# A change to a kernel

A Trainium2 kernel in raw Bass. Each change is traced through the code before it is run; then its result is given, and at the end why.

## The inputs

From the reference program:

~~~python
kernel_name = 'mk_seq_preln_d2_jaxref_r8_4f5690'
~~~

The reference program's inputs, by name, type and shape:

~~~text
L0_attn_x: float32 [4, 512, 256]
L0_attn_Wq: float32 [256, 256]
L0_attn_bq: float32 [256]
L0_attn_Wk: float32 [256, 256]
L0_attn_bk: float32 [256]
L0_attn_Wv: float32 [256, 256]
L0_attn_bv: float32 [256]
L0_attn_Wo: float32 [256, 256]
L0_attn_bo: float32 [256]
L0_ffn_router_w: float32 [256, 64]
L0_ffn_router_bias: float32 [64]
L0_ffn_wg: float32 [64, 256, 64]
L0_ffn_wu: float32 [64, 256, 64]
L0_ffn_wd: float32 [64, 64, 256]
L0_ffn_swg: float32 [2, 256, 256]
L0_ffn_swu: float32 [2, 256, 256]
L0_ffn_swd: float32 [2, 256, 256]
L1_attn_gamma: float32 [256]
L1_attn_beta: float32 [256]
L1_attn_W1: float32 [128, 256]
L1_attn_b1: float32 [128]
L1_attn_W2: float32 [64, 128]
L1_attn_b2: float32 [64]
L1_attn_W3: float32 [1, 64]
L1_attn_b3: float32 [1]
L1_attn_Wqkv: float32 [192, 256]
L1_attn_bqkv: float32 [192]
L1_attn_Wout: float32 [256, 64]
L1_attn_bout: float32 [256]
L1_ffn_weight: float32 [256, 256]
L1_ffn_scale_weight: float32 [256]
L1_ffn_bias: float32 [256]
~~~

## The kernel

This version passes the check below. Parts that the changes do not touch are left out, as marked.

~~~python
from collections import namedtuple
from contextlib import ExitStack
import concourse.bass as bass
from concourse import mybir
F32 = mybir.dt.float32
BF16 = mybir.dt.bfloat16
I32 = mybir.dt.int32
U32 = mybir.dt.uint32
ALU = mybir.AluOpType
ACT = mybir.ActivationFunctionType
AX = mybir.AxisListType
P = 128
B, S, D = 4, 512, 256
N = B * S
TB = S // P
TILES = N // P
C = D // P
EPS = 1e-5
HEADS0, HD0 = 4, 64
EXPERTS, FE, TOPK = 64, 64, 4
# ... lines 21 to 23 left out
GONE = -3.0e38
class Tally:
    def __init__(self, t=0, per=0, start=0):
        self.base, self.n = t * per + start, 0
    def up(self):
        self.n += 1
        return 1
    def now(self):
        return self.base + self.n
def chunked(ap):
    return ap.rearrange("(p c) n -> p c n", c=C)
def column(ap):
    return ap.rearrange("(p a) -> p a", a=1)
def everyone(ap):
    return ap.partition_broadcast(P)
FirstWeights = namedtuple("FirstWeights", "wq wk wv wo bq bk bv bo")
# ... lines 40 to 43 left out
class Kernel:
    def __init__(self, nc, ctx, ins, out):
        self.nc, self.ctx, self.i, self.out = nc, ctx, ins, out
    def sem(self, name):
        return self.ctx.enter_context(self.nc.semaphore(name))
class Statistics:
    def __init__(self, k, tag, local):
        def sb(name, shape):
            return local.enter_context(k.nc.sbuf_tensor(tag + name, shape, F32))
        self.tile_done, self.step, self.root = k.sem(tag + "_tile_done"), k.sem(tag + "_step"), k.sem(tag + "_root")
        self.stats = sb("stats", [P, TILES, 6])
# ... lines 55 to 92 stand in the diff
    i, W = k.i, k.w0
    with ExitStack() as local:
        s = Statistics(k, "ln0", local)
        block = local.enter_context(nc.Block())
        @block.sync
        def _(sp):
            for b in range(B):
                sp.dma_start(k.x[:, b * TB:b * TB + TB, :],
                             k.i["L0_attn_x"].rearrange("b (t p) d -> b p t d", p=P)[b]).then_inc(x_in[b], 16)
            for dst, name in ((W.wq, "Wq"), (W.wk, "Wk"), (W.wv, "Wv")):
                sp.dma_start(dst[:, :, :], chunked(i["L0_attn_" + name])).then_inc(k.w0_loaded, 16)
            sp.dma_start(W.wo[:, :, :], i["L0_attn_Wo"].rearrange("(c p) n -> p c n", p=P)).then_inc(k.w0_loaded, 16)
            for m in range(2):
                sp.dma_start(W.bq[:, m:m + 1], column(i["L0_attn_bq"][m * P:(m + 1) * P])).then_inc(k.w0_loaded, 16)
                sp.dma_start(W.bk[:, m:m + 1], column(i["L0_attn_bk"][m * P:(m + 1) * P])).then_inc(k.w0_loaded, 16)
            sp.dma_start(W.bv[:, :], everyone(i["L0_attn_bv"])).then_inc(k.w0_loaded, 16)
            sp.dma_start(W.bo[:, :], everyone(i["L0_attn_bo"])).then_inc(k.w0_loaded, 16)
        @block.vector
        def _(ve):
            for t in range(TILES):
                ve.wait_ge(x_in[t // TB], 16)
                ve.bn_stats(s.stats[:, t, :], k.x[:, t, :]).then_inc(s.tile_done, 1)
            finish_statistics(ve, k, s)
        @block.scalar
        def _(act):
            take_root(act, s)
        @block.gpsimd
        def _(pool):
            pool.memset(k.blank[:, :], 0.0).then_inc(k.blanked, 1)
            pool.memset(k.ident[:, :], 0.0).then_inc(ident_step, 1)
            pool.wait_ge(ident_step, 1)
            pool.affine_select(out=k.ident[:, :], in_=k.ident[:, :], compare_op=ALU.not_equal, fill=1.0, base=0,
                               pattern=[[-1, P]], channel_multiplier=1).then_inc(ident_step, 1)
            pool.wait_ge(ident_step, 2)
# ... lines 127 to 131 left out
def transpose_features(pe, k, psum, rows, i, c):
    picked = rows[:, i, :].rearrange("p (f c) -> p f c", c=C)[:, :, c]
    return pe.transpose(psum[:, i * P:(i + 1) * P], picked, k.ident[:, :])
def first_attention(k):
    nc = k.nc
    UNITS = HEADS0 * TB
    LAG = 3
    WSLOTS = LAG + 1
    END = B * UNITS
    LAST = END + 2 * TB + LAG
    normed, scored, peak, exped, inverse, weighted, turned, turned_kept = (k.sem("a0_" + n) for n in (
        "normed", "scored", "peak", "exped", "inverse", "weighted", "turned", "turned_kept"))
    mixed, mixed_kept, out_step, halved = (k.sem("a0_" + n) for n in ("mixed", "mixed_kept", "out_step", "halved"))
    filled, taken = ([k.sem(f"a0_{n}{r}") for r in range(2)] for n in ("filled", "taken"))
# ... lines 146 to 148 left out
    def piece(slot):
        b, u = divmod(slot, UNITS)
        kind, m = WINDOW.get(u, (None, 0))
        of = b - 1 if kind == "out" else b + 1
        return (kind, of, m) if kind and 0 <= of < B else None
    order = [(kind, 0, m) for kind, m in FIRST] + [p for s in range(END + UNITS) if (p := piece(s))]
    use_of = {p: (n % 2, n // 2) for n, p in enumerate(order)}
# ... lines 156 to 162 stand in the diff
        qk = sb("qk", [P, 2, 4, S])
        v = sb("v", [P, 2, TB, D])
        negpeak, total, inv = (sb(n, [P, END]) for n in ("negpeak", "total", "inv"))
        w = sb("w", [P, WSLOTS, S])
        wt = sb("wt", [P, 4, TB, S])
        ft = sb("ft", [P, 2, S])
        tmp = sb("tmp", [P, 2, S])
        scores = local.enter_context(nc.psum_tensor("a0scores", [P, 3, 512], F32))
        turn = local.enter_context(nc.psum_tensor("a0turn", [P, 2, 512], F32))
        mix = local.enter_context(nc.psum_tensor("a0mix", [P, 512], F32))
        prod = local.enter_context(nc.psum_tensor("a0prod", [P, 2, 512], F32))
        block = local.enter_context(nc.Block())
        W = k.w0
# ... lines 176 to 179 left out
        def mixes(slot):
            pair, j = divmod(slot - LAG - 2 * TB, 2 * TB)
            return (pair, j) if j < TB and 0 <= pair < 2 * B else None
        @block.sync
# ... lines 184 to 189 stand in the diff
            sp.dma_start(R.wv[:, :], wqkv[P:P + KW, :]).then_inc(k.raw_loaded, 16)
            sp.dma_start(R.wout[:, :, :], i["L1_attn_Wout"].rearrange("(o p) n -> p o n", p=P)).then_inc(k.raw_loaded, 16)
            sp.dma_start(R.wf[:, :, :], i["L1_ffn_weight"].rearrange("(o p) n -> p o n", p=P)).then_inc(k.raw_loaded, 16)
# ... lines 193 to 198 left out
            sp.dma_start(M.bqkv[:, :], everyone(i["L1_attn_bqkv"])).then_inc(k.small_loaded, 16)
            for z in range(2):
                half = slice(z * KW, (z + 1) * KW)
                sp.dma_start(M.w3[half, :], i["L1_attn_W3"].rearrange("o (g a) -> (o g) a", a=1)).then_inc(k.small_loaded, 16)
                sp.dma_start(M.b2[half, :], column(i["L1_attn_b2"])).then_inc(k.small_loaded, 16)
            sp.dma_start(M.b3[:, :], everyone(i["L1_attn_b3"])).then_inc(k.small_loaded, 16)
            sp.dma_start(M.bout[:, :], everyone(i["L1_attn_bout"])).then_inc(k.small_loaded, 16)
            sp.dma_start(M.bias[:, :], everyone(i["L1_ffn_bias"])).then_inc(k.small_loaded, 16)
# ... lines 207 to 209 left out
            for w in range(WIPES):
                sp.dma_start(slots[:, w, :, :], k.blank[:, :].unsqueeze(1).broadcast_to([P, part, 512])).then_inc(
                    k.slots_wiped, 16)
        def normalise_rows(ve, b):
            for j in range(TB):
# ... lines 215 to 217 left out
                ve.tensor_scalar(rows[:, j, :], k.x[:, t, :], k.mean[:, t:t + 1], k.rstd[:, t:t + 1],
                                 ALU.subtract, ALU.mult).then_inc(normed, 1)
        def weigh(ve, u):
            ve.wait_ge(exped, u + 1)
            ve.reciprocal(inv[:, u:u + 1], total[:, u:u + 1]).then_inc(inverse, 1)
# ... lines 223 to 225 left out
        def take_on_vector(ve, p):
# ... lines 227 to 232 left out
            if kind == "v":
                if b >= 2:
                    ve.wait_ge(mixed, 2 * (b - 2) + 2)
                ve.tensor_tensor(v[:, b % 2, 2 * h:2 * h + 2, :], src,
                                 W.bv[:, :].unsqueeze(1).broadcast_to([P, 2, D]), ALU.add).then_inc(taken[bank], 1)
            else:
# ... lines 239 to 241 left out
                ve.tensor_tensor(tmp[:, h, :].rearrange("p (t n) -> p t n", t=2), src,
                                 W.bo[:, :].unsqueeze(1).broadcast_to([P, 2, D]), ALU.add).then_inc(taken[bank], 1)
# ... lines 244 to 247 left out
                for t in range(b * TB + 2 * h, b * TB + 2 * h + 2):
                    ve.bn_stats(stat.stats[:, t, :], k.x[:, t, :]).then_inc(stat.tile_done, 1)
        @block.vector
        def _(ve):
            ve.wait_ge(k.w0_loaded, k.W0_LOADED)
            ve.tensor_scalar(half_bq[:, :], W.bq[:, :], 0.5, None, ALU.mult).then_inc(halved, 1)
# ... lines 254 to 257 left out
            for s in range(LAST):
                if s < END:
                    ve.wait_ge(scored, s + 1)
                    ve.tensor_reduce(negpeak[:, s:s + 1], scores[:, s % 3, :], AX.X, ALU.max,
                                     negate=True).then_inc(peak, 1)
                if 0 < s <= END:
                    weigh(ve, s - 1)
                if piece(s):
                    take_on_vector(ve, piece(s))
# ... lines 267 to 273 stand in the diff
                return
            bank, use = use_of[p]
            act.wait_ge(filled[bank], use + 1)
            if kind == "x":
# ... lines 278 to 280 left out
                act.activation(xt[:, m, :], prod[:, bank, :], ACT.Copy).then_inc(taken[bank], 1)
            else:
# ... lines 283 to 287 left out
                else:
                    act.activation(qk[:, b % 2, m, :], prod[:, bank, :], ACT.Identity,
                                   bias=W.bk[:, m - 2:m - 1]).then_inc(taken[bank], 1)
        @block.scalar
        def _(act):
# ... lines 293 to 296 left out
            for s in range(LAST):
                if 0 <= s - LAG < END:
                    u = s - LAG
                    h, q = unit(u)
                    act.wait_ge(turned, u + 1)
                    if h >= 4:
                        act.wait_ge(mixed, h // 2 - 1)
                    act.activation(wt[:, h % 4, :, q * P:(q + 1) * P],
                                   turn[:, u % 2, :].rearrange("p (j s) -> p j s", j=TB), ACT.Copy).then_inc(turned_kept, 1)
                if s < END:
                    act.wait_ge(peak, s + 1)
                    if s >= WSLOTS:
                        act.wait_ge(turned, s - WSLOTS + 1)
                    act.activation(w[:, s % WSLOTS, :], scores[:, s % 3, :], ACT.Exp, bias=negpeak[:, s:s + 1],
# ... lines 311 to 313 left out
                if mixes(s) and mixes(s)[1] == TB - 1:
                    pair = mixes(s)[0]
                    act.wait_ge(mixed, pair + 1)
                    if pair >= 2:
# ... lines 318 to 324 stand in the diff
            if use:
                pe.wait_ge(taken[bank], use)
            out = prod[:, bank, :]
# ... lines 328 to 330 left out
            if kind == "x":
                pe.wait_ge(normed, b * TB + TB)
                for j in range(TB):
                    mm = transpose_features(pe, k, out, rows, j, m)
# ... lines 335 to 355 left out
        def _(pe):
# ... lines 357 to 359 left out
            for s in range(LAST):
                if s < END and s % 2 == 0:
# ... lines 362 to 369 left out
                    for e in range(2):
                        half = slice(e * HD0, (e + 1) * HD0)
                        pe.matmul(scores[:, (s + e) % 3, :], qk[half, b % 2, h // 2, q * P:(q + 1) * P],
                                  qk[half, b % 2, 2 + h // 2, :], start=True, stop=True).then_inc(scored, 1)
                if 0 <= s - LAG < END:
# ... lines 375 to 381 left out
                    mm.then_inc(turned, 1)
# ... lines 383 to 402 left out
PAIRS = -(-(N * TOPK // P + EXPERTS - 1) // 2)
SLOTS_X = PAIRS * 2 * P
RING = 4
HELD = 20
ROWS = 8
SHARED_TILES = SHARED // P
# ... lines 409 to 415 stand in the diff
    step, counted = k.sem("e_step"), k.sem("e_counted")
    owners_kept, placed, scattered = k.sem("e_owners_kept"), k.sem("e_placed"), k.sem("e_scattered")
    gate_done, gated, hidden, down_done, added = (k.sem("e_" + n) for n in (
        "gate_done", "gated", "hidden", "down_done", "added"))
    rows_in = [k.sem(f"e_rows_in{r}") for r in range(ROWS)]
    weights_in, down_in = [k.sem(f"e_weights_in{r}") for r in range(HELD)], [k.sem(f"e_down_in{r}") for r in range(ROWS)]
    p_turned, p_kept, p_up, p_out = (k.sem("e_p_" + n) for n in ("turned", "kept", "up", "out"))
    stored = k.slots_stored
    PAD = EXPERTS + 8
# ... lines 425 to 432 stand in the diff
        before, thresholds, order = sb("before", [P, P]), sb("thresholds", [EXPERTS, TILES]), sb("order", [EXPERTS, P])
        ones = sb("ones", [P, TILES])
        ones_row = sb("ones_row", [EXPERTS, P])
        logit = sb("logit", [P, TILES, EXPERTS])
        ranked = sb("ranked", [P, TILES, PAD])
        best, cap = sb("best", [P, TILES, 8]), sb("cap", [P, 8])
        negpeak, picked, inv = sb("negpeak", [P, TILES]), sb("picked", [P, TILES]), sb("inv", [P, TILES])
        share = sb("share", [P, TILES, EXPERTS])
        chosen = sb("chosen", [P, TILES, EXPERTS])
        seen = sb("seen", [P, TILES + 1, EXPERTS])
        over, tiles_of = sb("over", [EXPERTS, TILES]), sb("tiles_of", [EXPERTS, 1])
        tiles_wide, begun = sb("tiles_wide", [EXPERTS, P]), sb("begun", [EXPERTS, P])
        owner, lane, down_rows = sb("owner", [1, P], I32), sb("lane", [P, 1]), sb("down_rows", [P, PAIRS], I32)
        base = sb("base", [P, EXPERTS])
        place = sb("place", [P, TILES, EXPERTS])
        top = sb("top", [P, TILES, 8])
        slot, weight = k.slot, k.weight
        match = sb("match", [P, TILES, EXPERTS])
        sg, hid = sb("sg", [P, 2, S]), sb("hid", [P, 2, S])
        xin = sb("xin", [P, ROWS, 2, D])
        wd = sb("wd", [P, HELD, D])
        yout = sb("yout", [P, RING, 2, D])
        wgu = sb("wgu", [P, HELD, 2, 2, C, FE])
        pxt = sb("pxt", [P, 2, 2, C, P])
        psg, phid = sb("psg", [P, 2, P]), sb("phid", [P, 2, P])
        bank = local.enter_context(nc.psum_tensor("ebank", [P, 8, 512], F32))
        xs, ys = k.slot_rows, k.slot_out
        block = local.enter_context(nc.Block())
        SHARED_BANKS, SHARED_OUT = ((0, 1), (2, 3)), 6
        TURN_BANKS, GATE_BANKS, OUT_BANKS = (0, 1), (2, 3), (slice(4, 6), slice(6, 8))
        LOGITS, ROUTE, OWNER = 6, 4, 5
        rank_at = bank[:, ROUTE, 0:EXPERTS]
        count_at = bank[0:EXPERTS, ROUTE, 64:64 + TILES]
        first_at = bank[:, ROUTE, 128:128 + EXPERTS]
        begun_at = bank[0:EXPERTS, ROUTE, 192:192 + P]
# ... lines 468 to 475 stand in the diff
            for h in range(SHARED_TILES):
                s, q = divmod(h, 2)
                sp.dma_start(swg[:, h, :, :], sgr[:, s, q, :, :]).then_inc(shared_in, 16)
                sp.dma_start(swu[:, h, :, :], sur[:, s, q, :, :]).then_inc(shared_in, 16)
                sp.dma_start(swd[:, h, :], sdr[h * P:(h + 1) * P, :]).then_inc(shared_in, 16)
# ... lines 481 to 495 left out
        def _(pool):
            pool.memset(before[:, :], 1.0).then_inc(made, 1)
            pool.memset(ones[:, :], 1.0).then_inc(made, 1)
            pool.memset(ones_row[:, :], 1.0).then_inc(made, 1)
            pool.memset(cap[:, 0:TOPK], -GONE).then_inc(made, 1)
            pool.memset(cap[:, TOPK:8], GONE).then_inc(made, 1)
            pool.memset(seen[:, 0, :], 0.0).then_inc(made, 1)
            pool.iota(thresholds[:, :], [[P, TILES]], base=0, channel_multiplier=0,
                      allow_small_or_imprecise_dtypes=True).then_inc(made, 1)
            pool.iota(order[:, :], [[1, P]], base=0, channel_multiplier=0,
                      allow_small_or_imprecise_dtypes=True).then_inc(made, 1)
            pool.iota(lane[:, :], [[1, 1]], base=-FE, channel_multiplier=1,
                      allow_small_or_imprecise_dtypes=True).then_inc(made, 1)
            pool.wait_ge(made, 9)
            pool.iota(lane[FE:P, :], [[1, 1]], base=-FE, channel_multiplier=1,
                      allow_small_or_imprecise_dtypes=True).then_inc(made, 1)
# ... lines 512 to 521 stand in the diff
                        in_=rows[:, t, :], in_offset=None).then_inc(scattered, 16)
            down_table = i["L0_ffn_wd"].rearrange("e f d -> (e f) d")
            pool.wait_ge(owners_kept, 3)
# ... lines 525 to 535 left out
            pool.wait_ge(scattered, 16 * TILES * TOPK)
            for m in range(ROWS):
                rows_of(m)
            for m in range(ROWS, PAIRS + 2):
                if m < PAIRS:
                    rows_of(m)
# ... lines 542 to 572 stand in the diff
            ve.wait_ge(step, n.now())
            ve.tensor_reduce(tiles_of[:, :], over[:, :], AX.X, ALU.add).then_inc(step, n.up())
            ve.wait_ge(step, n.now())
            ve.tensor_copy(tiles_wide[:, :], tiles_of[:, :].broadcast_to([EXPERTS, P])).then_inc(step, n.up())
            WIDE = n.now()
            ve.wait_ge(counted, 2)
            ve.tensor_scalar(base[:, :], first_at, float(P), 1.0, ALU.mult, ALU.add).then_inc(step, n.up())
            ve.tensor_tensor(begun[:, :], order[:, :], begun_at, ALU.is_ge).then_inc(step, n.up())
            BEGUN = n.now()
# ... lines 582 to 602 stand in the diff
            if part == 0:
                ve.wait_ge(exped, TILES)
                ve.tensor_tensor(share[:, :, :], share[:, :, :], chosen[:, :, :], ALU.mult).then_inc(step, n.up())
                ve.wait_ge(step, n.now())
                ve.tensor_reduce(picked[:, :], share[:, :, :], AX.X, ALU.add).then_inc(step, n.up())
                ve.wait_ge(step, n.now())
                ve.reciprocal(inv[:, :], picked[:, :]).then_inc(step, n.up())
                ve.wait_ge(step, n.now())
                ve.tensor_tensor(share[:, :, :], share[:, :, :], inv[:, :].unsqueeze(2).broadcast_to(wide),
# ... lines 612 to 615 left out
            ve.tensor_tensor(match[:, :, :], place[:, :, :], top[:, :, j:j + 1].broadcast_to(wide),
                             ALU.is_equal).then_inc(step, n.up())
# ... lines 618 to 620 left out
            ve.tensor_reduce(weight[:, :, j], match[:, :, :], AX.X, ALU.add).then_inc(step, n.up())
            if j == TOPK - 1:
                ve.wait_ge(step, n.now())
        def add_shared(ve, b):
            ve.wait_ge(down_done, (b + 1) * SHARED_TILES)
            for z in range(2):
                x = k.x[:, b * TB + 2 * z:b * TB + 2 * z + 2, :].rearrange("p t d -> p (t d)")
# ... lines 628 to 634 stand in the diff
            for u in range(UNITS0):
                b, h = divmod(u, SHARED_TILES)
                gate, up = SHARED_BANKS[u % 2]
# ... lines 638 to 647 left out
            for m in range(PAIRS + 1):
# ... lines 649 to 654 left out
                if m:
                    a = m - 1
                    ve.wait_ge(down_done, UNITS0 + a + 1)
                    if a >= RING:
                        ve.wait_ge(stored[a % RING], 16 * (a // RING))
# ... lines 660 to 670 stand in the diff
                act.wait_ge(gate_done, 2 * u + 1)
                if u >= 2:
                    act.wait_ge(hidden, u - 1)
                act.activation(sg[:, u % 2, :], bank[:, SHARED_BANKS[u % 2][0], :], ACT.Silu).then_inc(gated, 1)
            for m in range(PAIRS + 2):
                if m < PAIRS:
# ... lines 677 to 679 left out
                    act.activation(pxt[:, m % 2, :, :, :].rearrange("p e c t -> p (e c t)"),
                                   bank[:, TURN_BANKS[m % 2], :], ACT.Copy).then_inc(p_kept, 1)
# ... lines 682 to 692 left out
        def shared_in_part(pe, u):
            b, h = divmod(u, SHARED_TILES)
            gate, up = SHARED_BANKS[u % 2]
            if u >= 2:
                pe.wait_ge(hidden, u - 1)
            for w, dst in ((swg, gate), (swu, up)):
                for c in range(C):
                    mm = pe.matmul(bank[:, dst, :], w[:, h, c, :], xt[:, c, b * S:(b + 1) * S],
                                   start=c == 0, stop=c == C - 1)
                mm.then_inc(gate_done, 1)
        def shared_out_part(pe, u):
# ... lines 704 to 706 left out
                pe.wait_ge(added, 2 * b)
            for j in range(TB):
                mm = pe.matmul(bank[:, SHARED_OUT + j // 2, (j % 2) * D:(j % 2) * D + D], hid[:, u % 2, j * P:(j + 1) * P],
# ... lines 710 to 715 stand in the diff
                pe.wait_ge(p_kept, m - 1)
            for e in range(2):
                for c in range(C):
# ... lines 719 to 734 left out
        def down_pair(pe, m):
# ... lines 736 to 741 left out
            for e in range(2):
                half = slice(e * FE, (e + 1) * FE)
                mm = pe.matmul(bank[:, OUT_BANKS[m % 2], 0:D][:, e, :], phid[half, m % 2, :], wd[half, r, :],
                               start=True, stop=True)
# ... lines 746 to 771 stand in the diff
            pe.wait_ge(step, WIDE_AT)
            pe.matmul(first_at, tiles_wide[:, :], before[0:EXPERTS, 0:EXPERTS], start=True, stop=True)
# ... lines 774 to 779 stand in the diff
                shared_out_part(pe, u - 1)
            shared_out_part(pe, UNITS0 - 1)
            pe.wait_ge(added, 2 * B)
            pe.wait_ge(owners_kept, 3)
            turn_pair(pe, 0)
            for m in range(PAIRS + 1):
                if m + 1 < PAIRS:
                    turn_pair(pe, m + 1)
                if m < PAIRS:
# ... lines 789 to 795 stand in the diff
ROUNDS = -(-KEEP // 8)
def set_network_up(k, pool):
    bands, top, offdiag = k.network
    made, set_up = k.sem("s_made"), k.network_set_up
    pool.memset(bands[:, :], 0.0).then_inc(made, 1)
    pool.memset(top[:, :], 1.0).then_inc(made, 1)
    pool.memset(offdiag[:, :], 1.0).then_inc(made, 1)
    pool.wait_ge(made, 3)
    pool.affine_select(out=offdiag[:, :], in_=offdiag[:, :], compare_op=ALU.not_equal, fill=0.0, base=0,
                       pattern=[[-1, P]], channel_multiplier=1).then_inc(made, 1)
    pool.affine_select(out=top[:, 0:1], in_=top[:, 0:1], compare_op=ALU.is_ge, fill=0.0, base=KW - 1,
                       pattern=[[0, 1]], channel_multiplier=-1).then_inc(made, 1)
    pool.affine_select(out=top[:, 1:2], in_=top[:, 1:2], compare_op=ALU.is_ge, fill=0.0, base=-KW,
                       pattern=[[0, 1]], channel_multiplier=1).then_inc(made, 1)
    pool.wait_ge(made, 6)
# ... lines 811 to 815 left out
GROUPS = (range(0, 4), range(4, 8), range(8, 12), range(12, 15), range(15, 16))
# ... lines 817 to 819 left out
def pairwise_attention(k):
    nc = k.nc
    R = 4
    END = TILES * STEPS
# ... lines 824 to 833 left out
    on_vector, on_scalar, products, hidden, summed, sim_out = (k.sem("s_" + n) for n in (
        "on_vector", "on_scalar", "products", "hidden", "summed", "sim_out"))
    search, attend, exped, placed = (k.sem("s_" + n) for n in ("search", "attend", "exped", "placed"))
    combined, joined, rooted, steps = (k.sem("s_" + n) for n in ("combined", "joined", "rooted", "steps"))
    scaled, weights_turned, weights_ready, ordered = (k.sem("s_" + n) for n in (
        "scaled", "weights_turned", "weights_ready", "ordered"))
    normed, updated, turned, xt_ready, h_done, h_ready, qkv_done, qkv_ready = (k.sem("s_" + n) for n in (
        "normed", "updated", "turned", "xt_ready", "h_done", "h_ready", "qkv_done", "qkv_ready"))
    kv_stored = [k.sem(f"s_kv_stored{r}") for r in range(2)]
    ao_turned, ao_kept, out_done, closing, closed, rows_kept, x_turned, x_kept, finished, evicted = (k.sem("t_" + n) for n in (
        "ao_turned", "ao_kept", "out_done", "closing", "closed", "rows_kept", "x_turned", "x_kept", "finished", "evicted"))
    stored, halves = [k.sem(f"t_stored{z}") for z in range(2)], k.sem("t_halves")
    fetched = [k.sem(f"s_fetched{r}") for r in range(BACK)]
    gathered = [[k.sem(f"s_gathered{z}_{r}") for r in range(ROUNDS)] for z in range(2)]
    with ExitStack() as local:
        def sb(name, shape, dt=F32):
            return local.enter_context(nc.sbuf_tensor("s" + name, shape, dt))
# ... lines 851 to 855 left out
        best = k.raw.wqk[:, 0:16].rearrange("p (z n) -> p z n", z=2)
# ... lines 857 to 863 left out
        beside = local.enter_context(nc.psum_tensor("sbeside", [P, 3 * 512], F32))
# ... lines 865 to 870 left out
        rows = spare[:, 4096:5120].rearrange("p (t d) -> p t d", t=TB)
        xt = spare[:, 5120:6144].rearrange("p (c s) -> p c s", c=C)
        bias = spare[:, 6144:6144 + 3 * KW]
# ... lines 874 to 876 left out
        stats = k.blank[:, 0:96].rearrange("p (t n) -> p t n", n=6)
        half, spread, var, gain, shift = (k.blank[:, a:a + TB] for a in (96, 100, 104, 108, 112))
        under, std, r0, r1, roots = (k.blank[:, a:a + 2 * TB] for a in (116, 124, 132, 140, 148))
# ... lines 880 to 907 left out
        def rows_done(split, t, h):
            turn, part = divmod(t, len(split))
# ... lines 910 to 969 left out
        def spread_of(ve, b):
            own_tiles = slice(b * TB, (b + 1) * TB)
            mean = k.mean[:, own_tiles]
# ... lines 973 to 1024 left out
        def take_qkv(ve, b):
# ... lines 1026 to 1029 left out
            made = beside[:, 512:1536].rearrange("p (a n) -> p a n", a=2)[:, :, 0:6 * KW].rearrange("p a (t n) -> p a t n", t=2)
# ... lines 1031 to 1087 left out
        def add_dims(ve, n, z, after=WEIGHED):
# ... lines 1089 to 1103 left out
        def weigh_values(ve, n, d):
            half = slice(d * HEADS1, (d + 1) * HEADS1)
            ve.tensor_tensor(by_key(prod[:, 0:NEAR, half, :]), twos(n, KW + half.start, 0, NEAR), by_key(near),
                             ALU.mult).then_inc(attend, 1)
        def weigh_last_values(ve, n):
            both = lambda a: a.rearrange("p t e (d h) -> p t e d h", d=HD1)
# ... lines 1110 to 1157 left out
        def spread_out(ve, g):
            tiles, w = GROUPS[g], slice(0, len(GROUPS[g]))
# ... lines 1160 to 1166 left out
            ve.tensor_tensor(c["mean"], own_stats[:, :, 1], own_stats[:, :, 4], ALU.add).then_inc(closing, n.up())
            ve.tensor_tensor(c["half"], own_stats[:, :, 1], own_stats[:, :, 4], ALU.subtract).then_inc(closing, n.up())
            ve.tensor_tensor(c["spread"], own_stats[:, :, 2], own_stats[:, :, 5], ALU.add).then_inc(closing, n.up())
            ve.wait_ge(closing, n.now())
            ve.tensor_scalar(c["mean"], c["mean"], 0.5, None, ALU.mult).then_inc(closing, n.up())
            ve.scalar_tensor_tensor(out=c["half"], in0=c["half"], scalar=0.25, in1=c["half"], op0=ALU.mult,
                                    op1=ALU.mult).then_inc(closing, n.up())
            ve.tensor_scalar(c["spread"], c["spread"], 1.0 / D, EPS, ALU.mult, ALU.add).then_inc(closing, n.up())
            ve.wait_ge(closing, n.now())
            ve.tensor_tensor(c["var"], c["half"], c["spread"], ALU.add).then_inc(closing, n.up())
# ... lines 1177 to 1184 left out
            ve.tensor_tensor(c["r1"], c["r0"], c["r0"], ALU.mult).then_inc(closing, n.up())
            ve.wait_ge(closing, n.now())
            ve.tensor_tensor(c["r1"], c["r1"], c["var"], ALU.mult).then_inc(closing, n.up())
            ve.wait_ge(closing, n.now())
            ve.tensor_scalar(c["r1"], c["r1"], -0.5, 1.5, ALU.mult, ALU.add).then_inc(closing, n.up())
            ve.wait_ge(closing, n.now())
            ve.tensor_tensor(c["rstd"], c["r0"], c["r1"], ALU.mult).then_inc(closing, n.up())
# ... lines 1192 to 1451 left out
        def make_h(pe, b):
            pe.wait_ge(xt_ready, b * C + C)
# ... lines 1454 to 1464 left out
        def begin_out(pe, g, turns_of_x):
            tiles = GROUPS[g]
# ... lines 1467 to 1475 left out
            pe.wait_ge(attend, (tiles[-1] + 1) * ATTEND)
# ... lines 1477 to 1508 left out
        def _(pe):
# ... lines 1510 to 1525 left out
            pe.wait_ge(hidden, 2 * END)
            pe.wait_ge(sim_out, TILES)
            pe.wait_ge(updated, TILES)
            pe.wait_ge(placed, 4)
# ... lines 1530 to 1539 left out
def build(nc, ins, out):
    with ExitStack() as ctx:
        k = Kernel(nc, ctx, ins, out)
        def sb(name, shape, dt=F32, of=ctx):
            return of.enter_context(nc.sbuf_tensor(name, shape, dt))
        k.x = sb("x", [P, TILES, D])
        k.ident = sb("ident", [P, P])
        k.mean, k.rstd = sb("mean", [P, TILES]), sb("rstd", [P, TILES])
        k.w0_loaded, k.W0_LOADED = k.sem("w0_loaded"), 16 * 10
        k.small_loaded, k.SMALL_LOADED = k.sem("small_loaded"), 16 * 11
        k.small = Small(sb("gamma", [P, C]), sb("beta", [P, C]), sb("b1", [P, 1]), sb("bqkv", [P, 3 * KW]),
                        sb("w3", [P, 1]), sb("b2", [P, 1]), sb("b3", [P, 1]), sb("bout", [P, D]), sb("bias", [P, D]))
        k.raw_loaded, k.RAW_LOADED = k.sem("raw_loaded"), 16 * 8
        k.raw = RawWeights(sb("w1raw", [P, D]), sb("w2raw", [KW, P]), sb("wqkraw", [P, D]),
                           sb("wvraw", [KW, D]), sb("woutraw", [P, C, KW]),
                           sb("wfraw", [P, C, D]), sb("wscale", [P, C]))
        k.slot_rows = nc.dram_tensor("slot_rows", (SLOTS_X, D), F32, kind="Internal").ap()
        k.slot_out = nc.dram_tensor("slot_out", (SLOTS_X, D), F32, kind="Internal").ap()
# ... lines 1558 to 1571 stand in the diff
        k.q = sb("q", [P, TILES, KW])
        k.ao = sb("ao", [P, TILES, KW])
        with ExitStack() as local:
            k.network_set_up = k.sem("s_set_up")
            k.network = Network(sb("bands", [P, STEPS * 34], of=local), sb("top", [P, 2], of=local),
                                sb("offdiag", [P, P], of=local))
            with ExitStack() as inner:
                k.hneg, k.hplus = sb("hneg", [P, N], of=inner), sb("hplus", [P, N], of=inner)
                pairwise_attention(k)
INPUTS = ["L0_attn_x", "L0_attn_Wq", "L0_attn_bq", "L0_attn_Wk", "L0_attn_bk", "L0_attn_Wv", "L0_attn_bv",
          "L0_attn_Wo", "L0_attn_bo", "L0_ffn_router_w", "L0_ffn_router_bias",
# ... lines 1583 to 1600 left out
~~~

## The check

Each version is built for the chip and then run in the instruction-level simulator with its race detector on. The run must end, and the outputs must be finite and agree with the reference within bounds. A version can fail by a data race, a semaphore race, a deadlock, NaN or inf, wrong values, a read of memory that it has not written, or a refusal by the build. The simulator fills memory that was never written with NaN and refuses most reads of bytes that still belong to an earlier tile.

## Change 1, to the kernel above

~~~diff
--- before.py
+++ after.py
@@ -55,38 +55,39 @@
         self.half, self.spread, self.var, self.std, self.r0, self.r1 = (
             sb(n, [P, TILES]) for n in ("half", "spread", "var", "std", "r0", "r1"))
 ROOT_AT, STAT_STEPS = 7, 12
-def finish_statistics(ve, k, s, turn=0):
+def finish_statistics(ve, k, s, tiles=slice(0, TILES), turn=0):
     step = s.step
-    ve.wait_ge(s.tile_done, (turn + 1) * TILES)
+    ve.wait_ge(s.tile_done, tiles.stop)
     n = Tally(turn, STAT_STEPS)
-    if turn:
-        ve.wait_ge(step, n.now())
-    ve.tensor_tensor(k.mean[:, :], s.stats[:, :, 1], s.stats[:, :, 4], ALU.add).then_inc(step, n.up())
-    ve.tensor_tensor(s.half[:, :], s.stats[:, :, 1], s.stats[:, :, 4], ALU.subtract).then_inc(step, n.up())
-    ve.tensor_tensor(s.spread[:, :], s.stats[:, :, 2], s.stats[:, :, 5], ALU.add).then_inc(step, n.up())
+    mean, rstd = k.mean[:, tiles], k.rstd[:, tiles]
+    half, spread, var, std, r0, r1 = (v[:, tiles] for v in (s.half, s.spread, s.var, s.std, s.r0, s.r1))
+    ve.tensor_tensor(mean, s.stats[:, tiles, 1], s.stats[:, tiles, 4], ALU.add).then_inc(step, n.up())
+    ve.tensor_tensor(half, s.stats[:, tiles, 1], s.stats[:, tiles, 4], ALU.subtract).then_inc(step, n.up())
+    ve.tensor_tensor(spread, s.stats[:, tiles, 2], s.stats[:, tiles, 5], ALU.add).then_inc(step, n.up())
     ve.wait_ge(step, n.now())
-    ve.tensor_scalar(k.mean[:, :], k.mean[:, :], 0.5, None, ALU.mult).then_inc(step, n.up())
-    ve.scalar_tensor_tensor(out=s.half[:, :], in0=s.half[:, :], scalar=0.25, in1=s.half[:, :],
+    ve.tensor_scalar(mean, mean, 0.5, None, ALU.mult).then_inc(step, n.up())
+    ve.scalar_tensor_tensor(out=half, in0=half, scalar=0.25, in1=half,
                             op0=ALU.mult, op1=ALU.mult).then_inc(step, n.up())
-    ve.tensor_scalar(s.spread[:, :], s.spread[:, :], 1.0 / D, EPS, ALU.mult, ALU.add).then_inc(step, n.up())
+    ve.tensor_scalar(spread, spread, 1.0 / D, EPS, ALU.mult, ALU.add).then_inc(step, n.up())
     ve.wait_ge(step, n.now())
-    ve.tensor_tensor(s.var[:, :], s.half[:, :], s.spread[:, :], ALU.add).then_inc(step, n.up())
+    ve.tensor_tensor(var, half, spread, ALU.add).then_inc(step, n.up())
     assert n.n == ROOT_AT
     ve.wait_ge(s.root, turn + 1)
-    ve.reciprocal(s.r0[:, :], s.std[:, :]).then_inc(step, n.up())
+    ve.reciprocal(r0, std).then_inc(step, n.up())
     ve.wait_ge(step, n.now())
-    ve.tensor_tensor(s.r1[:, :], s.r0[:, :], s.r0[:, :], ALU.mult).then_inc(step, n.up())
+    ve.tensor_tensor(r1, r0, r0, ALU.mult).then_inc(step, n.up())
     ve.wait_ge(step, n.now())
-    ve.tensor_tensor(s.r1[:, :], s.r1[:, :], s.var[:, :], ALU.mult).then_inc(step, n.up())
+    ve.tensor_tensor(r1, r1, var, ALU.mult).then_inc(step, n.up())
     ve.wait_ge(step, n.now())
-    ve.tensor_scalar(s.r1[:, :], s.r1[:, :], -0.5, 1.5, ALU.mult, ALU.add).then_inc(step, n.up())
+    ve.tensor_scalar(r1, r1, -0.5, 1.5, ALU.mult, ALU.add).then_inc(step, n.up())
     ve.wait_ge(step, n.now())
-    ve.tensor_tensor(k.rstd[:, :], s.r0[:, :], s.r1[:, :], ALU.mult).then_inc(step, n.up())
+    ve.tensor_tensor(rstd, r0, r1, ALU.mult).then_inc(step, n.up())
     assert n.n == STAT_STEPS
     ve.wait_ge(step, n.now())
-def take_root(act, s, turn=0):
+def take_root(act, s, tiles=slice(0, TILES), turn=0):
     act.wait_ge(s.step, turn * STAT_STEPS + ROOT_AT)
-    act.activation(s.std[:, :], s.var[:, :], ACT.Sqrt).then_inc(s.root, 1)
+    act.activation(s.std[:, tiles], s.var[:, tiles], ACT.Sqrt).then_inc(s.root, 1)
+EARLY, LATE = slice(0, TILES - TB), slice(TILES - TB, TILES)
 def load_and_constants(k):
     nc = k.nc
     x_in, ident_step = [k.sem(f"x_in{b}") for b in range(B)], k.sem("ident_step")
@@ -156,7 +157,7 @@
     with ExitStack() as local:
         def sb(name, shape, dt=F32):
             return local.enter_context(nc.sbuf_tensor("a0" + name, shape, dt))
-        stat = Statistics(k, "ln1", local)
+        stat = k.stat1
         half_bq = sb("half_bq", [P, 2])
         rows = sb("rows", [P, TB, D])
         xt = sb("xt", [P, C, S])
@@ -184,6 +185,8 @@
         def _(sp):
             i, M = k.i, k.small
             R, wqkv = k.raw, i["L1_attn_Wqkv"]
+            sp.dma_start(k.wr[:, :, :], chunked(i["L0_ffn_router_w"])).then_inc(k.router_loaded, 16)
+            sp.dma_start(k.wrb[:, :], everyone(i["L0_ffn_router_bias"])).then_inc(k.router_loaded, 16)
             sp.dma_start(R.w1[:, :], i["L1_attn_W1"]).then_inc(k.raw_loaded, 16)
             sp.dma_start(R.w2[:, :], i["L1_attn_W2"]).then_inc(k.raw_loaded, 16)
             sp.dma_start(R.wqk[:, :], wqkv[0:P, :]).then_inc(k.raw_loaded, 16)
@@ -267,7 +270,11 @@
                 b, u = divmod(s, UNITS)
                 if u == 3 and b + 2 < B:
                     normalise_rows(ve, b + 2)
-            finish_statistics(ve, k, stat)
+                if s == END:
+                    finish_statistics(ve, k, stat, EARLY)
+                    for t in range(TILES - TB):
+                        ve.tensor_scalar(k.rows[:, t, :], k.x[:, t, :], k.mean[:, t:t + 1], k.rstd[:, t:t + 1],
+                                         ALU.subtract, ALU.mult)
         def take_on_scalar(act, p):
             kind, b, m = p
             if kind not in ("x", "qk"):
@@ -318,7 +325,8 @@
                         bank, use = use_of["out", pair // 2 - 1, 1]
                         act.wait_ge(filled[bank], use + 1)
                     act.activation(ft[:, pair % 2, :], mix[:, :], ACT.Copy).then_inc(mixed_kept, 1)
-            take_root(act, stat)
+                if s == END + LAG:
+                    take_root(act, stat, EARLY)
         def make(pe, p):
             kind, b, m = p
             bank, use = use_of[p]
@@ -409,7 +417,7 @@
 UNITS0 = SHARED_TILES * B
 def experts(k):
     nc, i = k.nc, k.i
-    loaded, shared_in = k.sem("e_loaded"), k.sem("e_shared_in")
+    shared_in = k.sem("e_shared_in")
     made, wide_made = k.sem("e_made"), k.sem("e_wide_made")
     normed, turned, xt_ready = k.sem("e_normed"), k.sem("e_turned"), k.sem("e_xt_ready")
     logits, exped = k.sem("e_logits"), k.sem("e_exped")
@@ -425,8 +433,7 @@
     with ExitStack() as local:
         def sb(name, shape, dt=F32):
             return local.enter_context(nc.sbuf_tensor("e" + name, shape, dt))
-        wr, bias = sb("wr", [P, C, EXPERTS]), sb("bias", [P, EXPERTS])
-        rows = sb("rows", [P, TILES, D])
+        wr, bias, rows = k.wr, k.wrb, k.rows
         xt = sb("xt", [P, C, N])
         swg, swu = sb("swg", [P, SHARED_TILES, C, P]), sb("swu", [P, SHARED_TILES, C, P])
         swd = sb("swd", [P, SHARED_TILES, D])
@@ -468,8 +475,6 @@
         owner_at = bank[:, OWNER, 0:P]
         @block.sync
         def _(sp):
-            sp.dma_start(wr[:, :, :], chunked(i["L0_ffn_router_w"])).then_inc(loaded, 16)
-            sp.dma_start(bias[:, :], everyone(i["L0_ffn_router_bias"])).then_inc(loaded, 16)
             sgr = i["L0_ffn_swg"].rearrange("s (p c) (q f) -> p s q c f", c=C, f=P)
             sur = i["L0_ffn_swu"].rearrange("s (p c) (q f) -> p s q c f", c=C, f=P)
             sdr = i["L0_ffn_swd"].rearrange("s h d -> (s h) d")
@@ -512,10 +517,11 @@
             pool.wait_ge(made, 10)
             pool.affine_select(out=before[:, :], in_=before[:, :], compare_op=ALU.is_ge, fill=0.0, base=-1,
                                pattern=[[1, P]], channel_multiplier=-1).then_inc(made, 1)
-            pool.wait_ge(placed, 1)
-            pool.wait_ge(normed, TILES)
+            pool.wait_ge(normed, TB)
             pool.wait_ge(k.slots_wiped, 16 * WIPES)
             for t in range(TILES):
+                if t % TB == 0:
+                    pool.wait_ge(placed, t // TB + 1)
                 for j in range(TOPK):
                     pool.indirect_dma_start(
                         out=xs[:, :], out_offset=bass.IndirectOffsetOnAxis(ap=slot[:, t, j:j + 1], axis=0),
@@ -542,31 +548,48 @@
                 if m - 2 >= HELD:
                     down_weights_of(m - 2)
         n = Tally()
-        def route(ve):
-            wide = [P, TILES, EXPERTS]
-            ve.memset(ranked[:, :, EXPERTS:PAD], GONE).then_inc(step, n.up())
-            ve.wait_ge(logits, B)
-            ve.tensor_copy(logit[:, :, :].rearrange("p (b t) e -> p b (t e)", b=2), bank[:, LOGITS:LOGITS + 2, :]).then_inc(step, n.up())
-            ve.wait_ge(loaded, 32)
+        def choose(ve, b):
+            tiles = slice(b * TB, (b + 1) * TB)
+            mine = [P, TB, EXPERTS]
+            ve.wait_ge(logits, b + 1)
+            ve.tensor_copy(logit[:, tiles, :].rearrange("p t e -> p (t e)"),
+                           bank[:, LOGITS + b // 2, (b % 2) * TB * EXPERTS:(b % 2 + 1) * TB * EXPERTS]).then_inc(step, n.up())
             ve.wait_ge(step, n.now())
-            ve.tensor_tensor(ranked[:, :, 0:EXPERTS], logit[:, :, :],
-                             bias[:, :].unsqueeze(1).broadcast_to(wide), ALU.add).then_inc(step, n.up())
-            ve.tensor_reduce(negpeak[:, :], logit[:, :, :], AX.X, ALU.max, negate=True).then_inc(wide_made, 1)
+            ve.tensor_tensor(ranked[:, tiles, 0:EXPERTS], logit[:, tiles, :],
+                             bias[:, :].unsqueeze(1).broadcast_to(mine), ALU.add).then_inc(step, n.up())
             ve.wait_ge(step, n.now())
-            for t in range(TILES):
+            for t in range(b * TB, (b + 1) * TB):
                 ve.max(best[:, t, :], ranked[:, t, :]).then_inc(step, n.up())
-            ve.wait_ge(made, 11)
             ve.wait_ge(step, n.now())
-            ve.tensor_tensor(best[:, :, :], best[:, :, :], cap[:, :].unsqueeze(1).broadcast_to([P, TILES, 8]),
+            ve.tensor_tensor(best[:, tiles, :], best[:, tiles, :], cap[:, :].unsqueeze(1).broadcast_to([P, TB, 8]),
                              ALU.min).then_inc(step, n.up())
             ve.wait_ge(step, n.now())
-            for t in range(TILES):
+            for t in range(b * TB, (b + 1) * TB):
                 ve.match_replace(ranked[:, t, :], best[:, t, :], ranked[:, t, :], GONE).then_inc(step, n.up())
             ve.wait_ge(step, n.now())
-            ve.tensor_scalar(chosen[:, :, :], ranked[:, :, 0:EXPERTS], GONE, None, ALU.is_equal).then_inc(step, n.up())
-            for t in range(TILES):
+            ve.tensor_scalar(chosen[:, tiles, :], ranked[:, tiles, 0:EXPERTS], GONE, None, ALU.is_equal).then_inc(step, n.up())
+            for t in range(b * TB, (b + 1) * TB):
                 ve.wait_ge(step, n.now())
                 ve.tensor_tensor(seen[:, t + 1, :], seen[:, t, :], chosen[:, t, :], ALU.add).then_inc(step, n.up())
+            ve.tensor_reduce(negpeak[:, tiles], logit[:, tiles, :], AX.X, ALU.max, negate=True).then_inc(wide_made, 1)
+        def give_places(ve, b):
+            tiles = slice(b * TB, (b + 1) * TB)
+            mine = [P, TB, EXPERTS]
+            ve.tensor_tensor(place[:, tiles, :], seen[:, tiles, :], base[:, :].unsqueeze(1).broadcast_to(mine),
+                             ALU.add).then_inc(step, n.up())
+            ve.wait_ge(step, n.now())
+            ve.tensor_tensor(place[:, tiles, :], place[:, tiles, :], chosen[:, tiles, :], ALU.mult).then_inc(step, n.up())
+            ve.wait_ge(step, n.now())
+            for t in range(b * TB, (b + 1) * TB):
+                ve.max(top[:, t, :], place[:, t, :]).then_inc(step, n.up())
+            ve.wait_ge(step, n.now())
+            ve.tensor_scalar(slot[:, tiles, :], top[:, tiles, 0:TOPK], -1.0, None, ALU.add).then_inc(placed, 1)
+        def route(ve):
+            ve.memset(ranked[:, :, EXPERTS:PAD], GONE).then_inc(step, n.up())
+            ve.wait_ge(k.router_loaded, 32)
+            ve.wait_ge(made, 11)
+            for b in range(B):
+                choose(ve, b)
             SEEN = n.now()
             ve.wait_ge(counted, 1)
             ve.tensor_tensor(over[:, :], count_at, thresholds[:, :], ALU.is_gt).then_inc(step, n.up())
@@ -582,21 +605,15 @@
             ve.wait_ge(step, n.now())
             ve.tensor_tensor(base[:, :], base[:, :], rank_at, ALU.add).then_inc(step, n.up())
             ve.wait_ge(step, n.now())
-            ve.tensor_tensor(place[:, :, :], seen[:, 0:TILES, :], base[:, :].unsqueeze(1).broadcast_to(wide),
-                             ALU.add).then_inc(step, n.up())
-            ve.wait_ge(step, n.now())
-            ve.tensor_tensor(place[:, :, :], place[:, :, :], chosen[:, :, :], ALU.mult).then_inc(step, n.up())
-            ve.wait_ge(step, n.now())
-            for t in range(TILES):
-                ve.max(top[:, t, :], place[:, t, :]).then_inc(step, n.up())
-            ve.wait_ge(step, n.now())
-            ve.tensor_scalar(slot[:, :, :], top[:, :, 0:TOPK], -1.0, None, ALU.add).then_inc(placed, 1)
+            give_places(ve, 0)
             ve.wait_ge(counted, 3)
             ve.tensor_scalar(owner[:, :], owner_at[0:1, :], -1.0, None, ALU.add).then_inc(owners_kept, 1)
             for z in range(2):
                 half = slice(z * FE, (z + 1) * FE)
                 ve.tensor_scalar(down_rows[half, :], owner_at.rearrange("p (m e) -> p m e", e=2)[half, :, z], float(FE),
                                  lane[half, :], ALU.mult, ALU.add).then_inc(owners_kept, 1)
+            for b in range(1, B):
+                give_places(ve, b)
             assert (SEEN, WIDE, BEGUN) == (SEEN_AT, WIDE_AT, BEGUN_AT), (SEEN, WIDE, BEGUN)
         def weigh_choices(ve, part):
             wide = [P, TILES, EXPERTS]
@@ -628,7 +645,8 @@
                 ve.tensor_tensor(x, x, bank[:, SHARED_OUT + z, :], ALU.add).then_inc(added, 1)
         @block.vector
         def _(ve):
-            for t in range(TILES):
+            finish_statistics(ve, k, k.stat1, LATE, 1)
+            for t in range(TILES - TB, TILES):
                 ve.tensor_scalar(rows[:, t, :], k.x[:, t, :], k.mean[:, t:t + 1], k.rstd[:, t:t + 1],
                                  ALU.subtract, ALU.mult).then_inc(normed, 1)
             route(ve)
@@ -660,11 +678,12 @@
                     ve.tensor_copy(yout[:, a % RING, :, :], bank[:, OUT_BANKS[a % 2], 0:D]).then_inc(p_out, 1)
         @block.scalar
         def _(act):
+            take_root(act, k.stat1, LATE, 1)
             for b in range(B):
                 for c in range(C):
                     act.wait_ge(turned, b * C + c + 1)
-                    act.activation(xt[:, c, b * S:(b + 1) * S], bank[:, c, :], ACT.Copy).then_inc(xt_ready, 1)
-            act.wait_ge(wide_made, 1)
+                    act.activation(xt[:, c, b * S:(b + 1) * S], bank[:, 2 * (b % 2) + c, :], ACT.Copy).then_inc(xt_ready, 1)
+            act.wait_ge(wide_made, B)
             for t in range(TILES):
                 act.activation(share[:, t, :], logit[:, t, :], ACT.Exp, bias=negpeak[:, t:t + 1]).then_inc(exped, 1)
             for u in range(UNITS0):
@@ -710,6 +729,24 @@
                                swd[:, h, :], start=h == 0 and j % 2 == 0, stop=h == SHARED_TILES - 1,
                                skip_group_check=True)
             mm.then_inc(down_done, 1)
+        def turn_batch(pe, b):
+            if b == B - 1:
+                pe.wait_ge(normed, TB)
+            if b >= 2:
+                pe.wait_ge(xt_ready, (b - 1) * C)
+            for c in range(C):
+                for j in range(TB):
+                    mm = transpose_features(pe, k, bank[:, 2 * (b % 2) + c, :], rows[:, b * TB:b * TB + TB, :], j, c)
+                mm.then_inc(turned, 1)
+        def logits_of(pe, b):
+            if b == 0:
+                pe.wait_ge(k.router_loaded, 32)
+            pe.wait_ge(xt_ready, (b + 1) * C)
+            for t in range(b * TB, (b + 1) * TB):
+                for c in range(C):
+                    mm = pe.matmul(bank[:, LOGITS + t // 8, (t % 8) * EXPERTS:(t % 8 + 1) * EXPERTS],
+                                   xt[:, c, t * P:(t + 1) * P], wr[:, c, :], start=c == 0, stop=c == C - 1)
+            mm.then_inc(logits, 1)
         def turn_pair(pe, m):
             pe.wait_ge(rows_in[m % ROWS], 16 * (m // ROWS + 1))
             if m >= 2:
@@ -746,26 +783,13 @@
             mm.then_inc(down_done, 1)
         @block.tensor
         def _(pe):
+            turn_batch(pe, 0)
             for b in range(B):
-                pe.wait_ge(normed, b * TB + TB)
-                if b:
-                    pe.wait_ge(xt_ready, b * C)
-                for c in range(C):
-                    for j in range(TB):
-                        mm = transpose_features(pe, k, bank[:, c, :], rows[:, b * TB:b * TB + TB, :], j, c)
-                    mm.then_inc(turned, 1)
-                if b == 0:
-                    pe.wait_ge(loaded, 32)
-                pe.wait_ge(xt_ready, b * C + C)
-                for j in range(TB):
-                    t = b * TB + j
-                    for c in range(C):
-                        mm = pe.matmul(bank[:, LOGITS + t // 8, (t % 8) * EXPERTS:(t % 8 + 1) * EXPERTS],
-                                       xt[:, c, t * P:(t + 1) * P], wr[:, c, :], start=c == 0, stop=c == C - 1)
-                mm.then_inc(logits, 1)
+                if b + 1 < B:
+                    turn_batch(pe, b + 1)
+                logits_of(pe, b)
             pe.wait_ge(shared_in, 16 * 3 * SHARED_TILES)
             shared_in_part(pe, 0)
-            shared_in_part(pe, 1)
             pe.wait_ge(step, SEEN_AT)
             pe.matmul(rank_at, before[:, :], seen[:, TILES, :], start=True, stop=True)
             pe.matmul(count_at, seen[:, TILES, :], ones[:, :], start=True, stop=True).then_inc(counted, 1)
@@ -774,6 +798,7 @@
             pe.matmul(begun_at, before[0:EXPERTS, 0:EXPERTS], tiles_wide[:, :], start=True, stop=True).then_inc(counted, 1)
             pe.wait_ge(step, BEGUN_AT)
             pe.matmul(owner_at, ones_row[:, :], begun[:, :], start=True, stop=True).then_inc(counted, 1)
+            shared_in_part(pe, 1)
             shared_out_part(pe, 0)
             for u in range(2, UNITS0):
                 shared_in_part(pe, u)
@@ -789,7 +814,7 @@
                     gate_pair(pe, m)
                 if m:
                     down_pair(pe, m - 1)
-SEEN_AT, WIDE_AT, BEGUN_AT = 53, 56, 58
+SEEN_AT, WIDE_AT, BEGUN_AT = 65, 68, 70
 ROOT_HALF = 0.5 ** 0.5
 STEP_I = 8
 STEPS = P // STEP_I
@@ -1558,14 +1583,18 @@
         k.slot, k.weight = sb("slot", [P, TILES, TOPK], I32), sb("weight", [P, TILES, TOPK])
         k.slots_stored = [k.sem(f"e_stored{r}") for r in range(RING)]
         k.blank, k.blanked, k.slots_wiped = sb("blank", [P, 512]), k.sem("blanked"), k.sem("slots_wiped")
-        with ExitStack() as local:
-            wq, wk, wv, wo = (sb("a0" + name, [P, C, D], of=local) for name in ("wq", "wk", "wv", "wo"))
-            bq, bk = sb("a0bq", [P, 2], of=local), sb("a0bk", [P, 2], of=local)
-            bv, bo = sb("a0bv", [P, D], of=local), sb("a0bo", [P, D], of=local)
-            k.w0 = FirstWeights(wq, wk, wv, wo, bq, bk, bv, bo)
-            load_and_constants(k)
-            first_attention(k)
-        experts(k)
+        with ExitStack() as both:
+            k.stat1, k.rows = Statistics(k, "ln1", both), sb("rows", [P, TILES, D], of=both)
+            k.wr, k.wrb = sb("wr", [P, C, EXPERTS], of=both), sb("wrb", [P, EXPERTS], of=both)
+            k.router_loaded = k.sem("router_loaded")
+            with ExitStack() as local:
+                wq, wk, wv, wo = (sb("a0" + name, [P, C, D], of=local) for name in ("wq", "wk", "wv", "wo"))
+                bq, bk = sb("a0bq", [P, 2], of=local), sb("a0bk", [P, 2], of=local)
+                bv, bo = sb("a0bv", [P, D], of=local), sb("a0bo", [P, D], of=local)
+                k.w0 = FirstWeights(wq, wk, wv, wo, bq, bk, bv, bo)
+                load_and_constants(k)
+                first_attention(k)
+            experts(k)
         k.w1t, k.wqkvt, k.w2t = sb("w1t", [P, C, P]), sb("wqkvt", [P, C, 3 * KW]), sb("w2t", [P, KW])
         k.woutt, k.wft = sb("woutt", [KW, D]), sb("wft", [P, C, D])
         k.kv_rows = [nc.dram_tensor(f"kv_rows{b}", (S, 2 * KW), F32, kind="Internal").ap() for b in range(B)]
~~~

### Trace

1. The diff, in order.
- `finish_statistics` and `take_root` gain `tiles`. The `tile_done` target becomes `tiles.stop`, and `if turn:` with its wait goes.
- `EARLY` is tiles 0..11 and `LATE` is 12..15. `stat` becomes `k.stat1`.
- Router DMAs move into the attention block, on `k.router_loaded`.
- At `s == END` the vector queue finishes EARLY and writes `k.rows` tiles 0..11 with no increment. The scalar queue takes the EARLY root at `s == END + LAG`.
- In `experts`, `wr`, `bias` and `rows` become outer buffers. Pool waits `normed` 4 and `placed` per batch.
- `route` splits into `choose(b)` and `give_places(b)`.
- Vector and scalar run LATE. Transposes alternate banks 0,1 and 2,3. `wide_made` is awaited at 4.
- PE uses `turn_batch` and `logits_of`. `shared_in_part(pe, 1)` moves later, the constants become 65, 68, 70, and lifetimes widen.

2. Statistics counts. EARLY has base 0: seven increments up to `ROOT_AT`, twelve in all, and the closing wait is `step` 12. LATE has base 12: its waits start at 15, the root is taken at 19, and `s.root` is awaited at 2. `tile_done` targets are 12 and 16. The removed turn wait would have asked for 12, which EARLY's final wait already gives. The ln0 call keeps target 16. These agree.

3. Can EARLY deadlock at s = 64? END = 64, LAG = 3, LAST = 75.
- Batch 2's "out" pieces lie in slots 48..63, since `of = b - 1`, so twelve `bn_stats` are issued by then.
- Vector then waits for a root taken at scalar slot 67. Scalar slots 64..66 need `turned` 62..64, and PE's turns depend on `weigh` of unit 63, which vector runs in slot 64 before the statistics.
- `mixes(70)` = (7, 3) is pair 7's last step, so batch 3's output cannot be made before then. No piece for batch 3 therefore stands between PE and slot 66. Lines 362 to 369 and 375 to 381 are left out, but nothing printed closes a cycle.

4. Is ln0's `k.mean` still needed when EARLY overwrites it? `normalise_rows` last runs for batch 3 at s = 19, far earlier on the same queue, and `finish_statistics` first waits `tile_done` for `bn_stats` that vector issues after it. Closed.

5. `k.rows` tiles 0..11 have no `then_inc`. In the next block PE's `turn_batch(0)` reads tiles 0..3 with no wait, since only `b == B - 1` waits `normed`. Order rests on the end of `nc.Block()`. The passing code already gives the attention block's local SBUF to the experts' buffers, which sync DMAs fill at once, so a block end must separate engines. Later vector instructions (the batch 3 `bn_stats`) also follow these writes. Whether that end awaits completion is not printed, and the Trainium skill does not say. This stays a smaller risk. Pool's scatter is better covered, because `normed` and `placed` come from vector after those writes.

6. Router load. `router_loaded` receives two DMAs, total 32. PE waits 32 before logits 0 and vector waits 32 in `route`. Full counts are used. Closed.

7. Transpose banks. Batch 0 takes banks 0,1; batch 1 takes 2,3. Batch 2 waits `xt_ready` 2 (batch 0 copied) and batch 3 waits 4. Scalar reads bank `2 * (b % 2) + c` after `turned` `b * C + c + 1`. `shared_in_part(0)` reuses 0,1 after `logits_of(3)` awaited 8. Part 1 reuses 2,3 likewise. Nothing overlaps here.

8. Logits banks. Who may touch bank 6 while vector reads it?
- `logits_of(0)` writes bank 6 columns 0..255, and `logits_of(1)` writes bank 6 columns 256..511 (`LOGITS + t // 8` for t = 4..7).
- `choose(0)` waits `logits` 1, then copies `bank[:, 6, 0:256]`.
- PE after `logits` 1 runs `turn_batch(2)`, waiting `xt_ready` 2, then `logits_of(1)`, waiting `xt_ready` 4. Both come from scalar. Neither awaits vector's copy.
- The old copy waited `logits` B, so PE had finished every logit. That wait is gone.

Columns are disjoint, but the bank and all four quadrants are shared. The Trainium skill's PSUM page states that a TensorE write and a VectorE read in one bank and quadrant at once collide even at disjoint columns, and asks for guarding by bank. No semaphore orders `choose(0)`'s read before or after `logits_of(1)`.

9. The same for bank 7. `choose(2)` waits `logits` 3 and reads columns 0..255, while `logits_of(3)` writes columns 256..511 after `xt_ready` 8. Vector is likely late by then, having run `choose(0)` and `choose(1)`, but only timing keeps them apart. For bank 6 the distance is short. Scalar's eight copies start after the LATE root. Meanwhile vector does five small operations, four row operations and a memset, then reads around when batch 1's logits are being formed. The overlap is plausible.

10. Step counts. One memset, then per batch 1 copy, 1 add, 4 max, 1 min, 4 replace, 1 chosen, 4 seen = 16. So 1 + 64 = 65, then 68 and 70. They match the constants.

11. `choose` hazards on vector. Each dependent operation follows a `step` wait, including the memset before `ve.max`. `cap` and `seen[:, 0]` are covered by `made` 11. `negpeak` signals `wide_made` four times, and scalar awaits 4. Nothing is open.

12. `give_places`. Seen, base, chosen and top are awaited. `slot` is incremented per batch, and pool awaits `t // TB + 1` at t = 0, 4, 8, 12. Batches 1..3 come after the owner work, which needs `counted` 3. PE reaches that after `shared_in_part(0)` and steps 65, 68, 70, with no dependence on pool's work after `made` 11. No cycle. Moving `shared_in_part(1)` later keeps `gate_done` in order.

13. Space. In the experts phase growth is six [P, 16] buffers plus a 384-byte one, under 1 KiB. The attention phase gains about 17 KiB, but its printed buffers lie far below the limit. The full sum cannot be formed. The changed operands are ordinary fp32 but for the int32 `slot`, and vector reads only one PSUM input per instruction.

14. Weighing. Counters, constants and waits for deadlock hold. The strongest fault is bank 6: vector's copy in `choose(0)` and PE's `logits_of(1)` are unordered in one bank, and bank 7 repeats it. The unsignalled `k.rows` writes are a second, weaker exposure of the same kind. The forecast is a race reported on a PSUM bank. What could save the version is a detector that looks only at bytes or only at actual overlap in time.

Verdict before the run: it fails with a data race (chance of passing: 36 in 100).

### Result

The version failed with a data race.

~~~text
PsumBankConflict: PSUM bank conflict (core 0): DVE READ(ebank) and the earlier PE WRITE(ebank) both use PSUM bank 6, partitions 0-31, and nothing orders them: the earlier instruction is PE instruction #550 and engine DVE is only synchronized with PE instructions through #536.
Prior Instruction I-5875 :  PE Matmult out=[dt.float32@ebank_set+3456:[[4096, 128], [1, 64]]] in=[dt.float32@wr_set+64:[[128, 128], [1, 64]], dt.float32@ext_set+2816:[[4096, 128], [1, 128]]] start_tensor_calc=False stop_tensor_calc=True tile_size=(128, 128) tile_position=(0, 0) 
Current Instruction I-4593 : DVE TensorCopy wait:S[e_logits]>=1 out=[dt.float32@elogit_set:[[1024, 128], [1, 256]]] in=[dt.float32@ebank_set+3072:[[4096, 128], [1, 256]]]  update:S[e_step]++1
~~~

## Trying a fix

Steps 8 and 9 found this. The read at `ebank` offset 3072 is `choose(0)`'s copy; the write at 3456 is bank 6 column 384, tile 6 in `logits_of(1)`. Each batch needs its own bank: 4 and 5 stay unused until PE waits `SEEN_AT`, after every copy.

~~~diff
--- before.py
+++ after.py
@@ -468,5 +468,5 @@
         SHARED_BANKS, SHARED_OUT = ((0, 1), (2, 3)), 6
         TURN_BANKS, GATE_BANKS, OUT_BANKS = (0, 1), (2, 3), (slice(4, 6), slice(6, 8))
-        LOGITS, ROUTE, OWNER = 6, 4, 5
+        LOGITS, ROUTE, OWNER = 4, 4, 5
         rank_at = bank[:, ROUTE, 0:EXPERTS]
         count_at = bank[0:EXPERTS, ROUTE, 64:64 + TILES]
@@ -554,5 +554,5 @@
             ve.wait_ge(logits, b + 1)
             ve.tensor_copy(logit[:, tiles, :].rearrange("p t e -> p (t e)"),
-                           bank[:, LOGITS + b // 2, (b % 2) * TB * EXPERTS:(b % 2 + 1) * TB * EXPERTS]).then_inc(step, n.up())
+                           bank[:, LOGITS + b, 0:TB * EXPERTS]).then_inc(step, n.up())
             ve.wait_ge(step, n.now())
             ve.tensor_tensor(ranked[:, tiles, 0:EXPERTS], logit[:, tiles, :],
@@ -745,5 +745,5 @@
             for t in range(b * TB, (b + 1) * TB):
                 for c in range(C):
-                    mm = pe.matmul(bank[:, LOGITS + t // 8, (t % 8) * EXPERTS:(t % 8 + 1) * EXPERTS],
+                    mm = pe.matmul(bank[:, LOGITS + b, (t % TB) * EXPERTS:(t % TB + 1) * EXPERTS],
                                    xt[:, c, t * P:(t + 1) * P], wr[:, c, :], start=c == 0, stop=c == C - 1)
             mm.then_inc(logits, 1)
~~~

Batches 0 to 3 now use banks 4 to 7, so each copy reads a bank that PE finished before the matching `logits` count. `rank_at` reuses bank 4 only after `step` 65, which counts all four copies; `owner_at` and the shared output come later still. No counter or space total changes. The remaining risks are the unsignalled `k.rows` writes across the block end and left-out lines that the first failure hid. A pass is more likely than not. Chance of passing: 77 in 100.

The patched version passed the check.

The run confirms that the reported bank conflict is gone and that nothing behind it stops the check; the patched version was not run on a chip. The patch cures the fault: each batch's logits have their own bank, with no wait added. The same three lines also mend the bank 7 pair of step 9, which no run tested alone. The unsignalled `k.rows` writes passed this check, which proves no more than that.

## Why change 1 failed

The rule comes from the Trainium skill's PSUM page and from the message: a TensorE write and a VectorE read of one bank and quadrant need an order between them, even at disjoint columns. Before the change, `ve.wait_ge(logits, B)` held the copy back until PE had written every batch's logits. A chip would be harmed too whenever the accesses overlap in time: the same page reports `PSUM_COLLISION` and wrong data for the reader (not run here).

The trace in hindsight. The forecast was right. Step 8 decided it, naming the exact pair and the missing edge between them.

Step 9's bank 7 conflict is the same fault one pair later. The doubt in step 5 about unsignalled `k.rows` writes rests on how a block ends, which is not printed. The patched version keeps those writes and passes, which settles it for the checker only. Step 3 leaned partly on left-out lines and step 13 could not form the full space sum. The patched version keeps both arrangements and met neither a deadlock nor a refusal.

To carry over. When one wait for all batches is split into a wait per batch, check whether the producer's next batch writes the same PSUM bank and quadrant that the consumer is still reading, even at other columns.
